# A change to a kernel

A Trainium2 kernel in Tile for eight cores. Each change is traced through the code before it is run; then its result is given, and at the end why.

## The inputs

From the reference program:

~~~python
kernel_name = 'mk_seq_postln_d1_jaxref_r8_c23313'
_drawn_inputs = setup_float32
def setup_float32(seed: int=0):
    np.random.seed(seed)
    _w = jnp.asarray
    def _L0_attn_setup():
        import math
        import jax, jax.numpy as jnp
        import numpy as np
        B, C, D = (4, 256, 128)
        DQ = DV = 64
        H = 16
        key = jax.random.key(0)
        kx, kq, kk, kv, kw = jax.random.split(key, 5)
        x = jax.random.normal(kx, (B, C, D), dtype=jnp.float32)
        Q = jax.random.normal(kq, (DQ, D, H), dtype=jnp.float32) / math.sqrt(D)
        K = jax.random.normal(kk, (DQ, D, H), dtype=jnp.float32) / math.sqrt(D)
        V = jax.random.normal(kv, (DV, D, H), dtype=jnp.float32) / math.sqrt(D)
        W = jax.random.normal(kw, (D, DV, H), dtype=jnp.float32) / math.sqrt(DV)
        return {'x': x, 'Q': Q, 'K': K, 'V': V, 'W': W}
    _L0_attn_in = _L0_attn_setup()
    def _L0_ffn_setup():
        import jax, jax.numpy as jnp
        import numpy as np
        B, T, C, H, E, K = (4, 128, 128, 512, 8, 2)
        key = jax.random.key(0)
        ks = jax.random.split(key, 5)
        scale = 0.02
        return {'x': jax.random.normal(ks[0], (B, T, C), dtype=jnp.float32), 'Wg': jax.random.normal(ks[1], (C, E), dtype=jnp.float32) * scale, 'W1': jax.random.normal(ks[2], (E, C, H), dtype=jnp.float32) * scale, 'W3': jax.random.normal(ks[3], (E, C, H), dtype=jnp.float32) * scale, 'W2': jax.random.normal(ks[4], (E, H, C), dtype=jnp.float32) * scale}
    _L0_ffn_in = _L0_ffn_setup()
    _d = {'L0_attn_x': _L0_attn_in['x'], 'L0_attn_Q': _L0_attn_in['Q'], 'L0_attn_K': _L0_attn_in['K'], 'L0_attn_V': _L0_attn_in['V'], 'L0_attn_W': _L0_attn_in['W'], 'L0_ffn_Wg': _L0_ffn_in['Wg'], 'L0_ffn_W1': _L0_ffn_in['W1'], 'L0_ffn_W3': _L0_ffn_in['W3'], 'L0_ffn_W2': _L0_ffn_in['W2']}
    _x0 = _d['L0_attn_x']
    _d['L0_attn_x'] = jax.random.normal(jax.random.fold_in(jax.random.key(0), 1), (32, 256, 128), dtype=_x0.dtype)
    del _x0
    return _d
def setup_float32(seed=0):
    import zlib
    import numpy as np
    out = dict(_drawn_inputs(seed))
    spreads = {}
    factors = {'L0_attn_Q': 8.0,
     'L0_attn_K': 8.0,
     'L0_ffn_Wg': 7.786,
     'L0_ffn_W1': 6.866,
     'L0_ffn_W3': 6.826,
     'L0_ffn_W2': 6.834}
    for name, (base, spread) in spreads.items():
        noise = np.random.default_rng([zlib.crc32(name.encode()), seed]).standard_normal(out[name].shape)
        drawn = base * np.exp(spread * noise) if base else spread * noise
        out[name] = jnp.asarray(drawn.astype(out[name].dtype))
    for name, factor in factors.items():
        out[name] = (out[name] * factor).astype(out[name].dtype)
    return out
def setup_inputs():
    return {k: jnp.asarray(v).astype(jnp.bfloat16) for k, v in setup_float32(0).items()}
~~~

## The kernel

This version passes the check below.

~~~python
from contextlib import ExitStack
import concourse.bass as bass
import concourse.tile as tile
from concourse import mybir
from concourse.kernels.custom_comms.operand import get_peer_info
from concourse.libnrt import PhysicalAddress, logical_to_physical_core_id
BF = mybir.dt.bfloat16
F16 = mybir.dt.float16
F32 = mybir.dt.float32
ACT = mybir.ActivationFunctionType
ALU = mybir.AluOpType
AX = mybir.AxisListType
H = 16
C = 104
def input_shard_spec():
    return {"L0_attn_x": (("core_a", "core_b", "hbm"), None, None)}
def kernel(tc, ins, outs):
    nc = tc.nc
    x_d, Q_d, K_d, V_d, W_d = (ins["L0_attn_" + k] for k in ("x", "Q", "K", "V", "W"))
    Wg_d, W1_d, W3_d, W2_d = (ins["L0_ffn_" + k] for k in ("Wg", "W1", "W3", "W2"))
    out_d = outs[0]
    with (
        tc.sbuf_pool(name="c", bufs=1) as cp,
        tc.sbuf_pool(name="w", bufs=3) as wp,
        tc.tile_pool(name="d", bufs=1, space=bass.MemoryType.DRAM) as dp,
        tc.psum_pool(name="ps", bufs=8) as ps,
        ExitStack() as stack,
    ):
        xtm = cp.tile([128, 8, 128], BF, name="xtm")
        xv = x_d[:, :, :].flatten_outer_dims().rearrange("(n p) d -> p n d", p=128)
        nc.sync.dma_start(out=xtm[:, 0:4], in_=xv[:, 0:4])
        qk = cp.tile([128, 2048], BF, name="qk")
        nc.sync.dma_start(out=qk[0:64, :], in_=Q_d[:, :, :].rearrange("q d h -> q (d h)"))
        nc.scalar.dma_start(out=qk[64:128, :], in_=K_d[:, :, :].rearrange("q d h -> q (d h)"))
        vn = cp.tile([64, 2048], BF, name="vn")
        nc.scalar.dma_start(out=vn[:], in_=V_d[:, :, :].rearrange("q d h -> q (d h)"))
        nc.sync.dma_start(out=xtm[:, 4:8], in_=xv[:, 4:8])
        wn = cp.tile([128, 1024], BF, name="wn")
        nc.sync.dma_start(out=wn[:], in_=W_d[:, :, :].rearrange("d v h -> d (v h)"))
        wg = cp.tile([128, 8], BF, name="wg")
        nc.sync.dma_start(out=wg[:], in_=Wg_d[:, :])
        w1 = cp.tile([128, 8, 512], BF, name="w1")
        w3 = cp.tile([128, 8, 512], BF, name="w3")
        w2 = cp.tile([128, 8, 4, 128], BF, name="w2")
        nc.sync.dma_start(out=w1[:], in_=W1_d[:, :, :].rearrange("e c h -> c e h"))
        nc.sync.dma_start(out=w3[:], in_=W3_d[:, :, :].rearrange("e c h -> c e h"))
        nc.sync.dma_start(out=w2[:], in_=W2_d[:, :, :].rearrange("e (j p) c -> p e j c", p=128))
        idf = cp.tile([128, 128], F32, name="idf")
        nc.gpsimd.memset(idf[:], 0.0)
        ident = nc.gpsimd.affine_select(out=idf[:], in_=idf[:], pattern=[[-1, 128]], compare_op=ALU.not_equal,
                                        fill=1.0, base=0, channel_multiplier=1)
        idb = cp.tile([128, 128], BF, name="idb")
        idh = cp.tile([128, 128], F16, name="idh")
        nc.vector.tensor_copy(idb[:], idf[:])
        nc.vector.tensor_copy(idh[:], idf[:])
        id16 = cp.tile([128, 128], BF, name="id16")
        nc.vector.tensor_scalar(id16[:], idf[:], 16.0, None, op0=ALU.mult)
        nhalf = cp.tile([128, 4], F32, name="nhalf")
        nc.vector.memset(nhalf[:], -0.5)
        every = [cp.tile([128, n, 7, 256], BF, name="every%d" % i) for i, n in enumerate((2, 1, 1))]
        for t in (every[0][:, 0], every[0][:, 1], every[1][:, 0], every[2][:, 0]):
            m = nc.gpsimd.memset(t.bitcast(F32), 0.0)
            tc.add_manual_dep(m.ins, ident.ins.name,
                              mybir.DependencyInfo(mybir.DependencyClass.NoSync, mybir.DependencyReason.DATA),
                              reason="the identity comes first")
        xT = cp.tile([128, 1024], BF, name="xT")
        qkw = cp.tile([128, 2, H, 64], BF, name="qkw")
        vw = cp.tile([128, H, 64], BF, name="vw")
        ww = cp.tile([128, 8, 128], BF, name="ww")
        wnp = cp.tile([128, H, 64], BF, name="wnp")
        def W_warm(n):
            pt = ps.tile([128, 128], F32, tag="s", name="pt")
            for _ in range(n):
                nc.tensor.matmul(pt[:], lhsT=idb[:], rhs=idb[:], start=True, stop=True)
        def W_x(hf):
            pt = ps.tile([128, 4, 128], BF, tag="s", name="pt")
            for t in range(4):
                nc.tensor.transpose(pt[:, t, :], xtm[:, 4 * hf + t, :], idb[:])
            nc.vector.tensor_copy(xT[:, 512 * hf:512 * hf + 512], pt[:].rearrange("p a b -> p (a b)"))
        def W_qk(h, n):
            qkv = qk[:].rearrange("p (d h) -> p h d", h=H)
            pt = ps.tile([128, n, 2, 64], BF, tag="s", name="pt")
            for i in range(n):
                nc.tensor.transpose(pt[:, i].rearrange("p a b -> p (a b)"), qkv[:, h + i, :], idb[:])
            nc.vector.tensor_copy(qkw[:, 0, h:h + n, :], pt[:, :, 0, :])
            nc.scalar.copy(qkw[:, 1, h:h + n, :], pt[:, :, 1, :])
        def W_v():
            vnv = vn[:].rearrange("p (d h) -> p h d", h=H)
            pt = ps.tile([128, 16, 64], BF, tag="s", name="pt")
            for i in range(16):
                nc.tensor.transpose(pt[:, i, :], vnv[:, i, :], idb[0:64, 0:64])
            nc.vector.tensor_copy(vw[:, 0:8, :], pt[:, 0:8, :])
            nc.any.tensor_copy(vw[:, 8:16, :], pt[:, 8:16, :])
        def W_wp(i):
            nc.gpsimd.tensor_copy(wnp[:, 4 * i:4 * i + 4, :], wn[:].rearrange("p (v h) -> p h v", h=H)[:, 4 * i:4 * i + 4, :])
        sel = cp.tile([128, 2, 2, 128], F16, name="sel")
        def W_sel(t):
            nc.gpsimd.memset(sel[:, t], 0.0)
            for n in range(2):
                nc.gpsimd.affine_select(out=sel[:, t, n], in_=sel[:, t, n], pattern=[[2, 128]],
                                        compare_op=ALU.not_equal, fill=1.0, base=n - 128 * t, channel_multiplier=-1)
        def W_w():
            pt = ps.tile([128, 8, 128], BF, tag="s", name="pt")
            for i in range(8):
                nc.tensor.transpose(pt[:, i, :], wnp[:, 2 * i:2 * i + 2, :].rearrange("p a b -> p (a b)"), idb[:])
            nc.any.tensor_copy(ww[:], pt[:])
        outv = out_d[:, :, :].rearrange("(r b) (p n) d -> p b r (n d)", p=128, b=4)
        outsb = cp.tile([128, 8, 128], BF, name="outsb")
        rl = cp.tile([128, 8, H], F32, name="rl")
        rk_all = cp.tile([128, 4, 2, 8], F16, name="rk_all")
        rs_all = cp.tile([128, 8], F32, name="rs_all")
        bad = cp.tile([128, 1], mybir.dt.int32, name="bad")
        flag = cp.tile([128, 32], BF, name="flag")
        def iota(shape, pattern, base, mult, dt, name):
            t = cp.tile([128] + shape, dt, name=name)
            nc.gpsimd.iota(t[:], pattern, base=base, channel_multiplier=mult, allow_small_or_imprecise_dtypes=True)
            return t
        i8 = iota([8], [[1, 8]], 0, 0, F32, "i8")
        ic = iota([C, 8], [[1, C], [0, 8]], 1, 0, F16, "ic")
        cmask = cp.tile([128, 128], F32, name="cmask")
        nc.gpsimd.memset(cmask[:], 0.0)
        nc.gpsimd.affine_select(out=cmask[:], in_=cmask[:], pattern=[[-1, 128]], compare_op=ALU.is_ge, fill=-3e38,
                                base=0, channel_multiplier=1)
        tri = cp.tile([128, 128], BF, name="tri")
        nc.gpsimd.memset(tri[:], 1.0)
        nc.gpsimd.affine_select(out=tri[:], in_=tri[:], pattern=[[1, 128]], compare_op=ALU.is_gt, fill=0.0, base=0,
                                channel_multiplier=-1)
        ones = cp.tile([128, 128], BF, name="ones")
        nc.vector.memset(ones[:], 1.0)
        again = dp.tile([128, 4, 7, 256], BF, name="again")
        flags = cp.tile([128, 8, 32], BF, name="flags")
        nc.gpsimd.memset(flags[:], 0.0)
        cc = stack.enter_context(tc.collective(replica_groups=[list(range(8))], shared_outs=[t[:] for t in every] + [flags[:], again[:]],
                                               sems=6))
        def gather(bs, sems, every):
            for arm in tc.SwitchCoreId([mybir.EngineType.Pool], n=256):
                rank = arm.logical % 8
                base = arm.logical - rank
                pas = [PhysicalAddress.from_phys(logical_to_physical_core_id(base + r, arm.node_id_4), node_id=arm.node_id_4)
                       for r in range(8)]
                assert pas[rank].phys == arm.pa.phys
                if rank == 0:
                    tot = sum(bin(get_peer_info(pas[r], pas[0]).peer_dma_mask).count("1") for r in range(1, 8))
                    cc.wait_entry_barrier(synchronizes=[every[:]])
                    cc.wait_inc(cc.sems[sems], tot * len(bs), acquire=[every[:]])
                else:
                    pi = get_peer_info(arm.pa, pas[0])
                    if every is again:
                        for b in bs:
                            nc.gpsimd.dma_start(
                                out=again[:, b], in_=outsb[:, 2 * b:2 * b + 2, :].rearrange("p a b -> p (a b)")
                                .unsqueeze(1).to_broadcast([128, 7, 256]))
                    for b in bs:
                        cc.remote_dma(every[:, b - bs[0], rank - 1, :], outsb[:, 2 * b:2 * b + 2, :].rearrange("p a b -> p (a b)"),
                                      remote_sem=cc.sems[sems], pid=pi.peer_pid,
                                      routing_id=pi.peer_routing_id, dma_engine_mask=pi.peer_dma_mask)
            for b in bs:
                nc.scalar.dma_start(out=outv[:, b, 0], in_=outsb[:, 2 * b:2 * b + 2, :].rearrange("p a b -> p (a b)"))
                nc.sync.dma_start(out=outv[:, b, 1:8], in_=every[:, b - bs[0]])
        groups = [[]]
        def phase(inst):
            groups[-1].append(inst)
            if len(groups) > 1:
                for p in groups[-2]:
                    tc.add_manual_dep(inst.ins, p.ins.name,
                                      mybir.DependencyInfo(mybir.DependencyClass.NoSync, mybir.DependencyReason.DATA),
                                      reason="keep the activation table")
        tiny = cp.tile([128, 1], F32, name="tiny")
        nc.vector.memset(tiny[:], 0.0)
        def new_phase(func):
            groups.append([])
            phase(nc.scalar.activation(tiny[:], tiny[:], func))
        epst = cp.tile([128, 1], F32, name="epst")
        nc.vector.memset(epst[:], 1e-5)
        def layernorm_last(r, dst):
            st = wp.tile([128, 2, 6], F32, tag="st", name="st")
            mv = wp.tile([128, 2, 2], F32, tag="mv", name="mv")
            rs = wp.tile([128, 2], F32, tag="rs", name="rs")
            for i in range(2):
                nc.vector.bn_stats(st[:, i, :], r[:, i, :])
                nc.vector.bn_aggr(mv[:, i, :], st[:, i, :])
            nc.scalar.activation(rs[:], mv[:, :, 1], ACT.Abs_reciprocal_sqrt, bias=epst[:])
            for i in range(2):
                nc.vector.tensor_scalar(dst[:, i, :], r[:, i, :], mv[:, i, 0:1], rs[:, i:i + 1],
                                        op0=ALU.subtract, op1=ALU.mult)
        def layernorm(r, dst, n, eps, rs=None):
            st = wp.tile([128, n, 6], F32, tag="st", name="st")
            mv = wp.tile([128, n, 2], F32, tag="mv", name="mv")
            for i in range(n):
                nc.vector.bn_stats(st[:, i, :], r[:, i, :])
            for i in range(n):
                nc.vector.bn_aggr(mv[:, i, :], st[:, i, :])
            if rs is None:
                rs = wp.tile([128, n], F32, tag="rs", name="rs")
            nc.vector.tensor_scalar(rs[:, 0:n], mv[:, :, 1], eps, None, op0=ALU.add)
            nc.gpsimd.tensor_tensor(rs[:, 0:n], rs[:, 0:n], nhalf[:, 0:n], op=ALU.pow)
            for i in range(n):
                nc.vector.tensor_scalar(dst[:, i, :], r[:, i, :], mv[:, i, 0:1], rs[:, i:i + 1],
                                        op0=ALU.subtract, op1=ALU.mult)
        qkTs, vs = {}, {}
        def start_half(hf):
            qkTs[hf] = wp.tile([128, 2, 8, 512], F16, tag="qkT", name="qkT", bufs=2)
            vs[hf] = wp.tile([128, 4, H, 65], F16, tag="v", name="v", bufs=2)
            nc.gpsimd.memset(vs[hf][:, :, :, 64:65], 1.0)
        def P_qk(hf, p, w):
            pj = ps.tile([128, 512], F32, tag="s", name="pj")
            nc.tensor.matmul(pj[:], lhsT=qkw[:, w, 2 * p:2 * p + 2, :].rearrange("p a b -> p (a b)"),
                             rhs=xT[:, 512 * hf:512 * hf + 512], start=True, stop=True)
            nc.any.tensor_copy(qkTs[hf][:, w, p, :], pj[:])
        def P_v(hf, t, g):
            pj = ps.tile([128, 8, 64], F32, tag="s", name="pj")
            nc.tensor.matmul(pj[:].rearrange("p a b -> p (a b)"),
                             lhsT=xT[:, 512 * hf + 128 * t:512 * hf + 128 * t + 128],
                             rhs=vw[:, 8 * g:8 * g + 8, :].rearrange("p a b -> p (a b)"),
                             start=True, stop=True)
            nc.any.tensor_copy(vs[hf][:, t, 8 * g:8 * g + 8, 0:64], pj[:])
        D = {}
        def S(b, p):
            d = D.setdefault(b, {})
            if p == 0:
                d["y"] = wp.tile([128, 2, H, 64], F16, tag="y", name="y", bufs=2)
            qkT = qkTs[b // 2]
            o = 256 * (b % 2)
            s = [ps.tile([128, 512], F32, tag="s", name="s") for _ in range(2)]
            for j in range(2):
                q = qkT[64 * j:64 * j + 64, 0, p, :]
                k = qkT[64 * j:64 * j + 64, 1, p, :]
                nc.tensor.matmul(s[j][:, 0:256], lhsT=k[:, o:o + 128], rhs=q[:, o:o + 256], start=True, stop=True)
                nc.tensor.matmul(s[j][:, 256:384], lhsT=k[:, o + 128:o + 256], rhs=q[:, o + 128:o + 256],
                                 start=True, stop=True)
            e = wp.tile([128, 2, 3, 128], BF, tag="e", name="e", bufs=6)
            for j in range(2):
                phase(nc.scalar.activation(e[:, j].rearrange("p b c -> p (b c)"), s[j][:, 0:384], ACT.Exp,
                                           scale=0.5 / 64))
            nc.gpsimd.affine_select(out=e[:, :, 0:3:2, :], in_=e[:, :, 0:3:2, :],
                                    pattern=[[0, 2], [0, 2], [1, 128]], compare_op=ALU.is_ge,
                                    fill=0.0, base=0, channel_multiplier=-1)
            d["e", p] = e
        def V(b, p):
            d = D[b]
            e, v, vt = d["e", p], vs[b // 2], 2 * (b % 2)
            yp = ps.tile([128, 2, 2, 65], F32, tag="s", name="yp")
            for j in range(2):
                hh = 2 * p + j
                nc.tensor.matmul(yp[:, 0, j, :], lhsT=e[:, j, 0, :], rhs=v[:, vt, hh, :], start=True, stop=True)
                nc.tensor.matmul(yp[:, 1, j, :], lhsT=e[:, j, 1, :], rhs=v[:, vt, hh, :], start=True, stop=False)
                nc.tensor.matmul(yp[:, 1, j, :], lhsT=e[:, j, 2, :], rhs=v[:, vt + 1, hh, :],
                                 start=False, stop=True)
            rr = rl[:, 2 * b:2 * b + 2, 2 * p:2 * p + 2]
            nc.vector.reciprocal(rr, yp[:, :, :, 64])
            nc.vector.tensor_tensor(d["y"][:, :, 2 * p:2 * p + 2, :], yp[:, :, :, 0:64],
                                    rr.unsqueeze(3).to_broadcast([128, 2, 2, 64]), op=ALU.mult)
        def T(b, qt):
            pt = ps.tile([128, 8, 128], F16, tag="s", name="pty")
            for p in range(8):
                nc.tensor.transpose(pt[:, p, :],
                                    D[b]["y"][:, qt, 2 * p:2 * p + 2, :].rearrange("p a b -> p (a b)"), idh[:])
            D[b]["yT", qt] = wp.tile([128, 8, 128], F16, tag="yT", name="yT", bufs=2)
            if b == 3:
                nc.scalar.copy(D[b]["yT", qt][:], pt[:])
            else:
                nc.vector.tensor_copy(D[b]["yT", qt][:], pt[:])
        def Z(b, qt):
            if qt == 0:
                D[b]["r1"] = ps.tile([128, 2, 128], F32, tag="s", name="r1")
            r1 = D[b]["r1"]
            nc.tensor.matmul(r1[:, qt, :], lhsT=id16[:], rhs=xtm[:, 2 * b + qt, :], start=True, stop=False)
            for p in range(8):
                nc.tensor.matmul(r1[:, qt, :], lhsT=D[b]["yT", qt][:, p, :], rhs=ww[:, p, :], start=False,
                                 stop=(p == 7))
            if qt == 1:
                D[b]["x1"] = wp.tile([128, 2, 128], F16, tag="x1", name="x1", bufs=4)
                with tc.high_priority():
                    layernorm(r1, D[b]["x1"], 2, 256e-5, rs_all[:, 2 * b:2 * b + 2])
        def R1(b):
            with tc.high_priority():
                R1_(b)
        def R1_(b):
            d = D[b]
            d["x1T"] = wp.tile([128, 2, 128], F16, tag="x1T", name="x1T", bufs=2)
            pt = ps.tile([128, 2, 128], F16, tag="s", name="ptx")
            for t in range(2):
                nc.tensor.transpose(pt[:, t, :], d["x1"][:, t, :], idh[:])
            nc.vector.tensor_copy(d["x1T"][:], pt[:])
        def R2(b):
            with tc.high_priority():
                R2_(b)
        def R2_(b):
            d = D[b]
            lg = ps.tile([128, 2, 8], F32, tag="s", name="lg")
            for t in range(2):
                nc.tensor.matmul(lg[:, t, :], lhsT=d["x1T"][:, t, :], rhs=wg[:], start=True, stop=True)
            m8 = wp.tile([128, 2, 8], F32, tag="m8", name="m8")
            ix = wp.tile([128, 2, 8], mybir.dt.uint32, tag="ix", name="ix")
            for t in range(2):
                nc.vector.max_with_indices(m8[:, t, :], ix[:, t, :], lg[:, t, :])
            oh = wp.tile([128, 2, 2, 8], F32, tag="oh", name="oh")
            nc.vector.tensor_tensor(oh[:], i8[:].unsqueeze(1).unsqueeze(1).to_broadcast([128, 2, 2, 8]),
                                    ix[:, :, 0:2].unsqueeze(3).to_broadcast([128, 2, 2, 8]), op=ALU.is_equal)
            mk = wp.tile([128, 2, 8], BF, tag="mk", name="mk")
            nc.vector.tensor_tensor(mk[:], oh[:, :, 0, :], oh[:, :, 1, :], op=ALU.add)
            d["mk"], d["m8"], d["oh"] = mk, m8, oh
        def R3(b):
            with tc.high_priority():
                R3_(b)
        def R3_(b):
            d = D[b]
            mk = d["mk"]
            cu = ps.tile([128, 2, 8], F32, tag="s", name="cu")
            nc.tensor.matmul(cu[:, 0, :], lhsT=tri[:], rhs=mk[:, 0, :], start=True, stop=True)
            nc.tensor.matmul(cu[:, 1, :], lhsT=tri[:], rhs=mk[:, 1, :], start=True, stop=False)
            nc.tensor.matmul(cu[:, 1, :], lhsT=ones[:], rhs=mk[:, 0, :], start=False, stop=True)
            rk = rk_all[:, b]
            nc.vector.scalar_tensor_tensor(rk, cu[:], 1.0, mk[:], op0=ALU.add, op1=ALU.mult)
            pm = wp.tile([128, 2, C, 8], F16, tag="pm", name="pm", bufs=2)
            for t in range(2):
                nc.vector.tensor_tensor(pm[:, t], ic[:], rk[:, t:t + 1, :].to_broadcast([128, C, 8]),
                                        op=ALU.is_equal)
            d["pm"] = pm
        def R4(b):
            with tc.high_priority():
                R4_(b)
        def R4_(b):
            d = D[b]
            m8, oh, pm = d["m8"], d["oh"], d["pm"]
            df = wp.tile([128, 2, 1], F32, tag="df", name="df")
            nc.vector.tensor_tensor(df[:], m8[:, :, 0:1], m8[:, :, 1:2], op=ALU.subtract)
            nc.scalar.activation(df[:], df[:], ACT.Tanh, scale=0.5)
            gg = wp.tile([128, 2, 2], F32, tag="gg", name="gg")
            nc.vector.tensor_scalar(gg[:, :, 0:1], df[:], 0.5, 0.5, op0=ALU.mult, op1=ALU.add)
            nc.vector.tensor_scalar(gg[:, :, 1:2], df[:], -0.5, 0.5, op0=ALU.mult, op1=ALU.add)
            og = wp.tile([128, 2, 2, 8], F32, tag="og", name="og")
            nc.vector.tensor_tensor(og[:].rearrange("p a b c -> p (a b) c"),
                                    oh[:].rearrange("p a b c -> p (a b) c"),
                                    gg[:].rearrange("p a b -> p (a b)").unsqueeze(2).to_broadcast([128, 4, 8]),
                                    op=ALU.mult)
            cb = wp.tile([128, 2, 8], F16, tag="cb", name="cb", bufs=2)
            nc.vector.tensor_tensor(cb[:], og[:, :, 0, :], og[:, :, 1, :], op=ALU.add)
            d["cb"] = cb
        def R5(b, k):
            d = D[b]
            t, e = k // 4, 2 * (k % 4)
            if k == 0:
                d["pg"] = wp.tile([128, 2, 8, C], F16, tag="pg", name="pg", bufs=2)
            nc.gpsimd.tensor_tensor(d["pg"][:, t, e:e + 2], d["pm"][:, t, :, e:e + 2].rearrange("p c e -> p e c"),
                                    d["cb"][:, t, e:e + 2].unsqueeze(2).to_broadcast([128, 2, C]), op=ALU.mult)
        def X(b):
            d = D[b]
            d["xgT"] = wp.tile([128, 8, C], F16, tag="xgT", name="xgT", bufs=3)
            d["eos"] = wp.tile([C, 8, 128], BF, tag="eos", name="eos", bufs=3)
            for g in range(2):
                xp = ps.tile([128, 4 * C], F32, tag="s", name="xp")
                for t in range(2):
                    nc.tensor.matmul(xp[:], lhsT=d["x1"][:, t, :],
                                     rhs=d["pm"][:, t, C // 2 * g:C // 2 * g + C // 2, :].rearrange("p a b -> p (a b)"),
                                     start=(t == 0), stop=(t == 1))
                nc.any.tensor_copy(d["xgT"][:, :, C // 2 * g:C // 2 * g + C // 2],
                                   xp[:].rearrange("p (c e) -> p e c", e=8))
        def Hs(b, e):
            d = D[b]
            hp = [ps.tile([128, 4 * C], F32, tag="s", name="hp") for _ in range(2)]
            for i, w in enumerate((w1, w3)):
                for j in range(4):
                    nc.tensor.matmul(hp[i][:, C * j:C * j + C], lhsT=w[:, e, 128 * j:128 * j + 128],
                                     rhs=d["xgT"][:, e, :], start=True, stop=True)
            sl = wp.tile([128, 4 * C], BF, tag="sl", name="sl")
            phase(nc.scalar.activation(sl[:], hp[0][:], ACT.Silu))
            hid = wp.tile([128, 4 * C], BF, tag="hid", name="hid", bufs=4)
            nc.vector.tensor_tensor(hid[:], sl[:], hp[1][:], op=ALU.mult)
            d["hid", e] = hid
        def E(b, e):
            d = D[b]
            if e % 4 == 0 or (b == 3 and e == 7):
                d["eo"] = ps.tile([C, 4, 128], F32, tag="s", name="eo")
            for j in range(4):
                nc.tensor.matmul(d["eo"][:, e % 4, :], lhsT=d["hid", e][:, C * j:C * j + C], rhs=w2[:, e, j, :],
                                 start=(j == 0), stop=(j == 3))
            if b == 3 and e == 6:
                with tc.high_priority():
                    nc.vector.tensor_copy(d["eos"][:, 4:7, :], d["eo"][:, 0:3, :])
            elif b == 3 and e == 7:
                with tc.high_priority():
                    nc.vector.tensor_copy(d["eos"][:, 7, :], d["eo"][:, 3, :])
            elif e % 4 == 3:
                nc.any.tensor_copy(d["eos"][:, e - 3:e + 1, :], d["eo"][:])
        def M(b, t):
            d = D[b]
            if t == 0:
                d["mg"] = wp.tile([C, 2, 8, 128], F16, tag="mg", name="mg", bufs=2)
            pt = ps.tile([C, 8, 128], F16, tag="s", name="ptg")
            for e in range(8):
                nc.tensor.transpose(pt[:, e, :], d["pg"][:, t, e, :], idh[:])
            nc.any.tensor_copy(d["mg"][:, :, :, 64 * t:64 * t + 64], pt[:].rearrange("c e (q n) -> c n e q", n=2))
        def Cm(b, part):
            d = D[b]
            if part == 0:
                d["cm"] = ps.tile([128, 2, 128], F32, tag="s", name="cm")
            cm = d["cm"]
            for t in range(2):
                for k in range(2 if part == 0 else 0):
                    nc.tensor.matmul(cm[:, t, :], lhsT=sel[:, k, t, :], rhs=d["x1"][:, k, :],
                                     start=(t == 0 and k == 0), stop=False, skip_group_check=True)
                for e in ((0, 1, 2, 3), (4, 5, 6, 7), (4, 5, 6), (7,))[part]:
                    nc.tensor.matmul(cm[:, t, :], lhsT=d["mg"][:, t, e, :], rhs=d["eos"][:, e, :],
                                     start=False, stop=(t == 1 and e == 7), skip_group_check=True)
            if part == 1:
                with tc.high_priority():
                    layernorm(cm, outsb[:, 2 * b:2 * b + 2, :], 2, 1e-5)
            if part == 3:
                layernorm_last(cm, outsb[:, 2 * b:2 * b + 2, :])
        def pipeline(first, items, second, extra, lag=2):
            n = len(items)
            for i in range(n + lag):
                if i < n:
                    first(*items[i])
                for f in extra.get(i, []):
                    f()
                if i >= lag:
                    second(*items[i - lag])
        def L(f, *a):
            return lambda: f(*a)
        def join(*ds):
            out = {}
            for d in ds:
                for k, v in d.items():
                    out.setdefault(k, []).extend(v)
            return out
        def spread(fs, n):
            return {i: fs[len(fs) * i // n:len(fs) * (i + 1) // n] for i in range(n)}
        def pairs(bs):
            return [(b, p) for b in bs for p in range(8)]
        def check():
            n = 8 * H
            fl = cp.tile([128, n + 8 + 64], BF, name="fl")
            lo = cp.tile([128, n], F32, name="lo")
            rlv = rl[:].rearrange("p a b -> p (a b)")
            nc.vector.tensor_scalar(lo[:], rlv, 1e-30, None, op0=ALU.is_ge)
            nc.vector.scalar_tensor_tensor(fl[:, 0:n], rlv, 1e30, lo[:], op0=ALU.is_le, op1=ALU.mult)
            nc.vector.tensor_scalar(fl[:, n:n + 8], rs_all[:], 1e-15, None, op0=ALU.is_ge)
            nc.vector.tensor_scalar(fl[:, n + 8:], rk_all[:].rearrange("p a b c -> p (a b c)"), float(C), None,
                                    op0=ALU.is_le)
            tot = cp.tile([128, 1], BF, name="tot")
            with nc.allow_low_precision("counts to 200, exact in bf16"):
                nc.vector.tensor_reduce(tot[:], fl[:], axis=AX.X, op=ALU.add)
            pa = ps.tile([128, 512], F32, tag="s", name="pa")
            pb = ps.tile([128, 512], F32, tag="s", name="pb")
            for t in (pa, pb):
                nc.tensor.matmul(t[:, 511:512], lhsT=ones[:], rhs=tot[:], start=True, stop=True)
            D["psum"] = pa, pb
            nc.vector.tensor_scalar(flag[:], pa[:, 511:512].to_broadcast([128, 32]), 128 * (n + 72) - 0.5, None,
                                    op0=ALU.is_lt)
        def share():
            cc.remote_dma_broadcast_einops(flags[:], flag[:], remote_sem=cc.sems[4], repeat="R p f -> S p R f")
            cc.wait_inc(cc.sems[4], 16, acquire=[flags[:]])
            nc.vector.tensor_reduce(bad[:], flags[:, :, 0], axis=AX.X, op=ALU.max)
        def safe(b, pa, pb):
            def tile_(shape, dt, name):
                return wp.tile(shape, dt, tag="safe_" + name, name="safe_" + name, bufs=1)
            tok = slice(256 * b, 256 * b + 256)
            vy = wp.tile([128, 2, 2, 1024], F32, tag="qkT", name="vy", bufs=2)
            v = vy[:, 0]
            y = vy[:, 1].rearrange("p a (h d) -> p a h d", h=H)
            for t in range(2):
                for g in range(2):
                    pj = pa[:, 0:512]
                    nc.tensor.matmul(pj, lhsT=xT[:, 256 * b + 128 * t:256 * b + 128 * t + 128],
                                     rhs=vw[:, 8 * g:8 * g + 8, :].rearrange("p a b -> p (a b)"),
                                     start=True, stop=True)
                    nc.vector.tensor_copy(v[:, t, 512 * g:512 * g + 512], pj)
            for h in range(H):
                qk_ = tile_([64, 2, 256], F32, "qk")
                for w in range(2):
                    pj = pa[0:64, 0:256]
                    nc.tensor.matmul(pj, lhsT=qkw[:, w, h, :], rhs=xT[:, tok], start=True, stop=True)
                    nc.vector.tensor_copy(qk_[:, w, :], pj)
                for t in range(2):
                    n = 128 * (t + 1)
                    sp = pb[:, 0:256]
                    nc.tensor.matmul(sp[:, 0:n], lhsT=qk_[:, 0, 128 * t:128 * t + 128], rhs=qk_[:, 1, 0:n],
                                     start=True, stop=True)
                    sc = tile_([128, 256], F32, "sc")
                    if t:
                        nc.vector.tensor_scalar(sc[:, 0:128], sp[:, 0:128], 0.5 / 64, None, op0=ALU.mult)
                    nc.vector.scalar_tensor_tensor(sc[:, n - 128:n], sp[:, n - 128:n], 0.5 / 64, cmask[:],
                                                   op0=ALU.mult, op1=ALU.add)
                    mx = tile_([128, 1], F32, "mx")
                    nc.vector.tensor_reduce(mx[:], sc[:, 0:n], axis=AX.X, op=ALU.max)
                    nc.vector.tensor_scalar(sc[:, 0:n], sc[:, 0:n], mx[:], None, op0=ALU.subtract)
                    pe = tile_([128, 256], F32, "pe")
                    nc.scalar.activation(pe[:, 0:n], sc[:, 0:n], ACT.Exp)
                    l = tile_([128, 1], F32, "l")
                    nc.vector.tensor_reduce(l[:], pe[:, 0:n], axis=AX.X, op=ALU.add)
                    nc.vector.reciprocal(l[:], l[:])
                    pT = tile_([128, 2, 128], F32, "pT")
                    yp = pb[:, 256:320]
                    for k in range(t + 1):
                        pt = pa[:, 256:384]
                        nc.tensor.transpose(pt, pe[:, 128 * k:128 * k + 128], idf[:])
                        nc.vector.tensor_copy(pT[:, k, :], pt)
                    for k in range(t + 1):
                        nc.tensor.matmul(yp, lhsT=pT[:, k, :], rhs=v[:, k, 64 * h:64 * h + 64],
                                         start=(k == 0), stop=(k == t))
                    nc.vector.tensor_scalar(y[:, t, h, :], yp, l[:], None, op0=ALU.mult)
            ww32 = tile_([128, 8, 128], F32, "ww")
            nc.vector.tensor_copy(ww32[:], ww[:])
            wg32 = tile_([128, 8], F32, "wg")
            nc.vector.tensor_copy(wg32[:], wg[:])
            x1 = tile_([128, 2, 128], F32, "x1")
            x1T = tile_([128, 2, 128], F32, "x1T")
            x1Tb = tile_([128, 256], BF, "x1Tb")
            r = tile_([128, 2, 128], F32, "r")
            cbs = tile_([128, 2, 8], F32, "cb")
            for t in range(2):
                yT = tile_([128, 8, 128], F32, "yT")
                for p in range(8):
                    pt = pa[:, 256:384]
                    nc.tensor.transpose(pt, y[:, t, 2 * p:2 * p + 2, :].rearrange("p a b -> p (a b)"), idf[:])
                    nc.vector.tensor_copy(yT[:, p, :], pt)
                z = pa[:, 384:512]
                for p in range(8):
                    nc.tensor.matmul(z, lhsT=yT[:, p, :], rhs=ww32[:, p, :], start=(p == 0), stop=(p == 7))
                nc.vector.scalar_tensor_tensor(r[:, t, :], z, 1.0 / 16, xtm[:, 2 * b + t, :],
                                               op0=ALU.mult, op1=ALU.add)
            layernorm(r, x1, 2, 1e-5)
            for t in range(2):
                pt = pa[:, 256:384]
                nc.tensor.transpose(pt, x1[:, t, :], idf[:])
                nc.vector.tensor_copy(x1T[:, t, :], pt)
                nc.vector.tensor_copy(x1Tb[:, 128 * t:128 * t + 128], pt)
                lg = pb[:, 320:328]
                nc.tensor.matmul(lg, lhsT=x1T[:, t, :], rhs=wg32[:], start=True, stop=True)
                m8 = tile_([128, 8], F32, "m8")
                ix = tile_([128, 8], mybir.dt.uint32, "ix")
                nc.vector.max_with_indices(m8[:], ix[:], lg)
                oh = tile_([128, 2, 8], F32, "oh")
                nc.vector.tensor_tensor(oh[:], i8[:].unsqueeze(1).to_broadcast([128, 2, 8]),
                                        ix[:, 0:2].unsqueeze(2).to_broadcast([128, 2, 8]), op=ALU.is_equal)
                df = tile_([128, 1], F32, "df")
                nc.vector.tensor_tensor(df[:], m8[:, 0:1], m8[:, 1:2], op=ALU.subtract)
                nc.scalar.activation(df[:], df[:], ACT.Tanh, scale=0.5)
                gg = tile_([128, 2], F32, "gg")
                nc.vector.tensor_scalar(gg[:, 0:1], df[:], 0.5, 0.5, op0=ALU.mult, op1=ALU.add)
                nc.vector.tensor_scalar(gg[:, 1:2], df[:], -0.5, 0.5, op0=ALU.mult, op1=ALU.add)
                nc.vector.tensor_scalar(oh[:, 0, :], oh[:, 0, :], gg[:, 0:1], None, op0=ALU.mult)
                nc.vector.scalar_tensor_tensor(cbs[:, t, :], oh[:, 1, :], gg[:, 1:2], oh[:, 0, :],
                                               op0=ALU.mult, op1=ALU.add)
            r2 = tile_([128, 2, 128], F32, "r2")
            nc.vector.tensor_copy(r2[:], x1[:])
            for e in range(8):
                hid = tile_([128, 4, 256], BF, "hid")
                for j in range(4):
                    hp = [pa[:, 0:256], pa[:, 256:512]]
                    for i, w in enumerate((w1, w3)):
                        nc.tensor.matmul(hp[i], lhsT=w[:, e, 128 * j:128 * j + 128], rhs=x1Tb[:],
                                         start=True, stop=True)
                    sl = tile_([128, 256], BF, "sl")
                    nc.scalar.activation(sl[:], hp[0], ACT.Silu)
                    nc.vector.tensor_tensor(hid[:, j, :], sl[:], hp[1], op=ALU.mult)
                for t in range(2):
                    eo = pb[:, 384:512]
                    for j in range(4):
                        nc.tensor.matmul(eo, lhsT=hid[:, j, 128 * t:128 * t + 128], rhs=w2[:, e, j, :],
                                         start=(j == 0), stop=(j == 3))
                    nc.vector.scalar_tensor_tensor(r2[:, t, :], eo, cbs[:, t, e:e + 1], r2[:, t, :],
                                                   op0=ALU.mult, op1=ALU.add)
            sel32 = tile_([128, 2, 2, 128], F32, "sel")
            nc.vector.tensor_copy(sel32[:], sel[:])
            for n in range(2):
                z = pa[:, 256 + 128 * n:384 + 128 * n]
                for t in range(2):
                    nc.tensor.matmul(z, lhsT=sel32[:, t, n, :], rhs=r2[:, t, :], start=(t == 0), stop=(t == 1))
                nc.vector.tensor_copy(r[:, n, :], z)
            layernorm(r, outsb[:, 2 * b:2 * b + 2, :], 2, 1e-5)
        def guard():
            rv = nc.values_load(bad[0:1, 0:1], min_val=0, max_val=1)
            with tc.If(rv > 0, preferred_fallthrough_block=False):
                for b in range(4):
                    safe(b, *D["psum"])
                gather([0, 1, 2, 3], 5, again)
        def gates(b, step, n):
            return {step + i: [L(R5, b, n * i + k) for k in range(n)] for i in range(8 // n)}
        with tc.manual_schedule(engines={mybir.EngineType.PE, mybir.EngineType.Pool}):
            new_phase(ACT.Exp)
            start_half(0)
            start_half(1)
            W_warm(20)
            W_x(0)
            W_qk(0, 4)
            P_qk(0, 0, 0)
            P_qk(0, 0, 1)
            W_qk(4, 8)
            P_qk(0, 1, 0)
            P_qk(0, 1, 1)
            qk2 = {p: [L(P_qk, 0, p, 0), L(P_qk, 0, p, 1)] for p in range(8)}
            p1 = [L(P_qk, 1, p, w) for p in range(8) for w in range(2)]
            v1 = [L(P_v, 1, t, g) for g in range(2) for t in range(4)]
            p1 = p1[0:4] + v1[0:2] + p1[4:8] + v1[2:4] + p1[8:12] + v1[4:6] + p1[12:16] + v1[6:8]
            pipeline(S, pairs(range(4)), V, join({
                0: qk2[2], 1: [L(W_v)] + qk2[3], 2: [L(P_v, 0, 0, 0), L(P_v, 0, 1, 0), L(W_qk, 12, 4)] + qk2[4],
                3: qk2[5] + [L(P_v, 0, 0, 1)], 4: qk2[6] + [L(P_v, 0, 1, 1)], 5: qk2[7] + [L(W_x, 1)],
                6: [L(P_v, 0, 2, 0), L(P_v, 0, 3, 0)], 10: [L(W_w)], 9: [L(W_sel, 0)], 11: [L(W_sel, 1)], 7: [L(P_v, 0, 2, 1), L(P_v, 0, 3, 1)],
                12: [L(T, 0, 0), L(T, 0, 1)], 13: [L(Z, 0, 0)], 14: [L(Z, 0, 1)], 18: [L(R1, 0)], 19: [L(R2, 0)],
                21: [L(R3, 0), L(R4, 0)], 23: [L(X, 0)], 34: [L(M, 0, 0)]},
                {k: [L(R5, 0, i)] for i, k in enumerate((22, 24, 26, 28, 30, 32, 33, 34))}, {
                20: [L(T, 1, 0), L(T, 1, 1)], 21: [L(Z, 1, 0)], 22: [L(Z, 1, 1)], 26: [L(R1, 1)], 27: [L(R2, 1)],
                29: [L(R3, 1), L(R4, 1)], 31: [L(X, 1)]}, {
                28: [L(T, 2, 0)], 29: [L(T, 2, 1)], 30: [L(Z, 2, 0)], 31: [L(Z, 2, 1)]},
                {4 + i: [L(W_wp, i)] for i in range(4)}, {8 + i: p1[3 * i // 2:3 * (i + 1) // 2] for i in range(16)}), lag=3)
            new_phase(ACT.Silu)
            pipeline(Hs, pairs(range(4)), E, join(gates(1, 0, 2), {
                1: [L(R1, 2)], 2: [L(T, 3, 0), L(R2, 2), L(M, 0, 1)], 3: [L(T, 3, 1), L(Z, 3, 0)],
                5: [L(Z, 3, 1)], 6: [L(R3, 2), L(R4, 2)], 11: [L(X, 2)],
                8: [L(Cm, 0, 0)], 9: [L(R1, 3)], 10: [L(R2, 3)],
                13: [L(R3, 3), L(R4, 3)], 12: [L(Cm, 0, 1)], 16: [L(X, 3)]}, gates(2, 7, 2), gates(3, 15, 2), {
                6: [L(M, 1, 0)], 7: [L(M, 1, 1)], 13: [L(M, 2, 0)], 14: [L(M, 2, 1)],
                16: [L(Cm, 1, 0)], 19: [L(Cm, 1, 1)],
                20: [L(M, 3, 0), lambda: gather([0, 1], 0, every[0])],
                21: [L(M, 3, 1)], 22: [L(check)], 24: [L(Cm, 2, 0)], 27: [L(Cm, 2, 1)],
                28: [L(share), lambda: gather([2], 1, every[1])], 33: [L(Cm, 3, 0)]}), lag=3)
            Cm(3, 2)
            new_phase(ACT.Abs_reciprocal_sqrt)
            Cm(3, 3)
        gather([3], 2, every[2])
        guard()
~~~

## The check

Each version is built for the chip and then run in the instruction-level simulator with its race detector on. The run must end, and the outputs must be finite and agree with the reference within bounds. A version can fail by a data race, a semaphore race, a deadlock, NaN or inf, wrong values, a read of memory that it has not written, or a refusal by the build. The simulator fills memory that was never written with NaN and refuses most reads of bytes that still belong to an earlier tile. Tile gives a tile its slot at its first write; tiles of one tag take their slots in the order in which the code first writes them, while other ready work may be reordered; a deadlock over slots is found when the kernel is built.

## Change 1, to the kernel above

~~~diff
--- before.py
+++ after.py
@@ -408,14 +408,15 @@
                     layernorm(cm, outsb[:, 2 * b:2 * b + 2, :], 2, 1e-5)
             if part == 3:
                 layernorm_last(cm, outsb[:, 2 * b:2 * b + 2, :])
-        def pipeline(first, items, second, extra, lag=2):
+        def pipeline(first, items, second, extra, lag, g=1):
             n = len(items)
-            for i in range(n + lag):
-                if i < n:
+            for k in range(0, n + lag, g):
+                for i in range(k, min(k + g, n)):
                     first(*items[i])
-                for f in extra.get(i, []):
-                    f()
-                if i >= lag:
+                for i in range(k, min(k + g, n + lag)):
+                    for f in extra.get(i, []):
+                        f()
+                for i in range(max(k, lag), min(k + g, n + lag)):
                     second(*items[i - lag])
         def L(f, *a):
             return lambda: f(*a)
@@ -605,7 +606,7 @@
                 20: [L(T, 1, 0), L(T, 1, 1)], 21: [L(Z, 1, 0)], 22: [L(Z, 1, 1)], 26: [L(R1, 1)], 27: [L(R2, 1)],
                 29: [L(R3, 1), L(R4, 1)], 31: [L(X, 1)]}, {
                 28: [L(T, 2, 0)], 29: [L(T, 2, 1)], 30: [L(Z, 2, 0)], 31: [L(Z, 2, 1)]},
-                {4 + i: [L(W_wp, i)] for i in range(4)}, {8 + i: p1[3 * i // 2:3 * (i + 1) // 2] for i in range(16)}), lag=3)
+                {4 + i: [L(W_wp, i)] for i in range(4)}, {7 + i: p1[3 * i // 2:3 * (i + 1) // 2] for i in range(16)}), lag=4, g=2)
             new_phase(ACT.Silu)
             pipeline(Hs, pairs(range(4)), E, join(gates(1, 0, 2), {
                 1: [L(R1, 2)], 2: [L(T, 3, 0), L(R2, 2), L(M, 0, 1)], 3: [L(T, 3, 1), L(Z, 3, 0)],
~~~

### Trace

1. Hunks in order.
 - Hunk 1 rewrites `pipeline`. `lag` loses its default, `g=1` is added, and the loop steps by `g`, issuing `g` calls of `first`, then `g` positions of `extra`, then `g` calls of `second`. It can touch the order of tiles written by S, V, the extras, Hs and E, among them PSUM tag `s` (8 slots), tag `e` (6), and tags `y`, `yT`, `qkT`, `v`.
 - Hunk 2 changes the first call to `lag=4, g=2` and moves the `p1` spread from keys 8+i to 7+i. It touches `qkTs[1]`, `vs[1]` and the PSUM tiles `pj`.

2. Loop bounds, first call: n=32, lag=4, so k=0,2,...,34.
 - k=0: S items 0,1, extras 0,1, and V over `range(max(0,4), 2)`, which is empty. k=2: `range(4,4)` is empty.
 - k=4: S 4,5, extras 4,5, V items 0,1. k=16: S 16,17, extras 16,17, V 12,13.
 - k=32: `range(32, 32)` gives no S; extras 32,33; V 28,29. k=34: extras 34,35; V 30,31.
 - All 32 items reach both functions, and the highest key, 34 (`34: [L(M, 0, 0)]`), is executed.

3. Second call: it passes `lag=3` and leaves g=1. At k, `range(k, min(k+1,32))` is one Hs, then extra k, then `range(max(k,3), k+1)` is one E when k≥3. It runs k=0..34, exactly as the old body did. No other call used the old default `lag=2`, so its removal breaks nothing.

4. Does S read `qkTs[0]` before it is written? S items 0,1 read p=0,1, written by the four `P_qk(0, ...)` calls before the pipeline.
 - S 2,3 at k=2 read p=2,3; `0: qk2[2], 1: [L(W_v)] + qk2[3]` both ran at k=0.
 - S 4,5 at k=4: `qk2[4]` at key 2 and `qk2[5]` at key 3, both in k=2.
 - S 6,7 at k=6: `qk2[6]` at key 4 and `qk2[7]` at key 5, in k=4. They need heads 12..15, written by `L(W_qk, 12, 4)` at key 2.
 Every pair lands one group ahead of its reader. Batch 1 reads the same tile at column 256.

5. Does S read `qkTs[1]` in time? The list `p1` holds: 0-3 P_qk p=0,1; 4-5 P_v; 6-9 p=2,3; 10-11 P_v; 12-15 p=4,5; 16-17 P_v; 18-21 p=6,7; 22-23 P_v. Key 7+i takes `p1[3*i//2:3*(i+1)//2]`.
 - Before k=16, keys up to 15 (i≤8) have run: indices 0..12. S 16,17 need 0-3.
 - Before k=18, i≤10: 0..15. S 18,19 need 6-9.
 - Before k=20, i≤12: 0..18. S 20,21 need 12-15.
 - Before k=22, i≤14: 45//2=22, so 0..21. S 22,23 need 18-21; index 21 is the last one covered.
 With the old 8+i, k=22 would have seen only 0..20, so the shift is what satisfies the last pair. Is the earlier start legal? Key 7 is in k=6 and reads xT columns 512 and up, written by `L(W_x, 1)` at key 5 in k=4. All heads of `qkw` exist after key 2.

6. V's inputs.
 - V(0,0), V(0,1) at k=4 read `vs[0]` t=0,1, heads 0..3: P_v(0,0,0) and P_v(0,1,0) at key 2, after W_v at key 1.
 - V(0,4) at k=8 needs the g=1 halves, from keys 3 and 4.
 - V item 8 at k=12 needs t=2,3: key 6; item 12 at k=16 needs key 7.
 - V item 16 at k=20 needs indices 4,5, long done. V item 20 at k=24 needs 16,17. Item 24 at k=28 needs t=2,3 g=0, indices 10,11. Item 28 at k=32 needs 22,23, key 22.
 The column of ones comes from the memset in `start_half`. No read precedes its write.

7. Tag `e`, `bufs=6`. At group k, S items k and k+1 are written before V items k-4 and k-3, so items k-4..k+1 are live: six tiles. Does item k+1 wait on a V that PE has not yet reached? Slot reuse needs item k-5 released; V(k-5) was issued in group k-2, which ran items k-6 and k-5. At k=6: item 7 takes item 1's slot, and V item 1 was issued at k=4. The fit is exact, and each wait points backward in PE order.

8. Extras that need finished V work: T(0,·) at key 12 needs V items 0..7; item 7 is i=11, group 10. T(1,·) at key 20 needs item 15, i=19, group 18. T(2,0) at key 28 needs item 23, i=27, group 26. T(3,·) comes in the second pipeline, after item 31 at k=34. Each has one group boundary in hand.

9. Tag `y`, 2 slots, first written in V. y of b=2 is first written at V item 16 (k=20), after T(0,1) in group 12. y of b=3 is first written at V item 24 (k=28), after T(1,1) at key 20. Tag `yT`, 2 slots: T(1,0) at key 20 follows Z(0,1) at key 14, and T(2,0) at key 28 follows Z(1,1) at key 22.

10. PSUM tag `s`: can the long-lived `r1` block the PE queue? Z(0,0) is key 13 (end of k=12's extras), Z(0,1) key 14 (k=14). Between them come one `pj` (i=6, `p1[9:10]`), two `yp`, and four `s` from S 14,15: seven tiles. With r1 that makes eight. Even under strict rotation, r1's own slot is wanted only by the eighth later tile, which comes after Z(0,1), because key 14 places Z before the p1 items.
 Z(1,0) at key 21: one `pj` (`p1[21:22]`), two `yp`, four `s` from S 22,23; then key 22 gives R5, which uses no PSUM, and Z(1,1). Seven again. Z(2,0) and Z(2,1) share k=30, with only X(1)'s two `xp` between. Every other tile in this stretch has its writers and reader issued together, so no cycle forms.

11. Accumulation bits: the Trainium skill's PSUM page says that a `first_mm` matmul clears the bits of its whole bank in the written quadrants. Z(·,0) finishes its nine matmuls before Z(·,1) starts in the same bank, and V and X run their chains unbroken. Grouping moves whole calls and never splits one, so no partial sum loses its bits.

12. Pool order and activation phases: the e masks of S k,k+1 now precede that group's extras, with `pow` from Z after them. `pow` waits on vector work fed by matmuls already earlier in PE order, and V waits on masks four items back. All dependencies run backward in code order. `new_phase(ACT.Silu)` still follows all 64 Exp calls. M(0,0) at key 34 precedes R5(0,7), but reads t=0, written by R5 0..3; index 7 writes t=1.

13. Router chain: R1(0) key 18, R2 key 19, R3/R4 key 21, R5 from 22, X key 23 keep their relative order, so tags `pm`, `pg`, `x1T` and the three-slot tags see the same sequence. Semaphores, `gather`, `share` and `guard` are untouched, and SBUF does not grow.

14. Weighing: no fault was found. The riskiest new access is S 22,23 reading `qkTs[1]` p=6,7, closed by `7 + i` in the spread; next is the exact fit of `bufs=6` for `e`, closed by the V of group k-2. Under strict rotation the seven tiles around r1 would leave no slack, but they do not cross. The forecast is a pass.

Verdict before the run: it passes the check (chance of passing: 94 in 100).

### Result

The version passed the check.

## Why change 1 passed

A near version read memory that it had not written, or went out of bounds:

~~~text
concourse.bass_interp.WorkerFailure: Worker process crashed during simulation: 1 (exit code 1), 2 (exit code 1), 3 (exit code 1), 4 (exit code 1), 5 (exit code 1), 6 (exit code 1), 7 (exit code 1), 8 (exit code 1)
Worker 1 raised RuntimeError: Attempt to read data for sbuf tensor qkT_185 (id: 44) accessed memory that's uninitialized
(The other workers' errors are in this exception's `raised`, and on stderr.)
~~~

From that version to this one:

~~~diff
--- before.py
+++ after.py
@@ -607,5 +607,5 @@
                 29: [L(R3, 1), L(R4, 1)], 31: [L(X, 1)]}, {
                 28: [L(T, 2, 0)], 29: [L(T, 2, 1)], 30: [L(Z, 2, 0)], 31: [L(Z, 2, 1)]},
-                {4 + i: [L(W_wp, i)] for i in range(4)}, {8 + i: p1[3 * i // 2:3 * (i + 1) // 2] for i in range(16)}), lag=3, g=2)
+                {4 + i: [L(W_wp, i)] for i in range(4)}, {7 + i: p1[3 * i // 2:3 * (i + 1) // 2] for i in range(16)}), lag=4, g=2)
             new_phase(ACT.Silu)
             pipeline(Hs, pairs(range(4)), E, join(gates(1, 0, 2), {
~~~

Grouping by two puts S 22 and 23 ahead of every extra with key 22 or 23. S(2,7) is item 23; it reads both halves of `qkTs[1]` at p=7, and its keys come from `p1[21]`, which is `P_qk(1, 7, 1)`.

With `7 + i`, keys up to 21 run before k=22, so i reaches 14 and the slices cover `p1[0:22]`. Index 21 is written in the extras of k=20, just ahead of its reader.

The near version kept `8 + i`. There i reaches only 13 and the slices cover `p1[0:21]`, so index 21 falls at key 22, after S 23 in code order. The run stopped at `qkT_185`, "uninitialized". The message names a `qkT` tile but not the reader; only S reads these tiles, and by the count S(2,7) is the only S read left uncovered (its k=16, 18 and 20 groups have 0..11, 0..14 and 0..17).

The change of `lag` from 3 to 4 moves V, not S, so it does not mend this read; `lag=4` with `8 + i` was not run. The rule comes from the code and the check: a tile's bytes must be written earlier in code order than a matmul such as S's reads them.

Tag `e` also fits: six tiles live for `bufs=6`.

On a chip. No chip run of this version is shown, and a pass in the simulator leaves that open.

The trace in hindsight. Step 5 decided it: at k=22 the new spread covers 0..21 and the old one 0..20, and S 23 needs 21. The near version's message then named a `qkT` tile, as that count predicts. Recounted, step 7's six live `e` tiles and step 10's seven `s` tiles between the two halves of `r1` both hold. The pass settles for the simulator and the build that neither tight fit deadlocks. No step rested on left-out lines.

To carry over. When a software pipeline starts issuing its first stage in groups, recount for each group which fill-in writes have already been issued, and check the last item of the group against the last slice before it.
